# A change to a kernel

A Trainium2 kernel in raw Bass. Each change is traced through the code before it is run; then its result is given, and at the end why.

## The inputs

From the reference program:

~~~python
kernel_name = 'mk_seq_preln_d1_jaxref_r8_752ed8'
~~~

The reference program's inputs, by name, type and shape:

~~~text
L0_attn_x: float32 [8, 512, 128]
L0_attn_W_spec: float32 [128, 128]
L0_attn_W_decay: float32 [128, 64]
L0_attn_b_decay: float32 [64]
L0_attn_freqs: float32 [64]
L0_attn_W_out: float32 [128, 128]
L0_ffn_w_q: float32 [128, 2048]
L0_ffn_bn_gamma: float32 [2048]
L0_ffn_bn_beta: float32 [2048]
L0_ffn_keys: float32 [8, 32, 2, 128]
L0_ffn_down_embed: float32 [1024, 128]
L0_ffn_up_embed: float32 [1024, 128]
~~~

## The kernel

This version passes the check below. Parts that the changes do not touch are left out, as marked.

~~~python
from contextlib import ExitStack
import math
import concourse.bass as bass
from concourse import mybir
ALU = mybir.AluOpType
ACT = mybir.ActivationFunctionType
AX = mybir.AxisListType
F32 = mybir.dt.float32
F16 = mybir.dt.float16
U32 = mybir.dt.uint32
P = 128
D = 128
SEQ = 512
GROUPS = 8
TILES = SEQ // P
NTOK = GROUPS * SEQ
F = 64
H = 8
KD = 128
NK = 32
TOP = 8
HF = 2 * H
LO = 8
CH = TILES * H
COLS = SEQ // 2
EPS = 1e-5
ROUND = 1.5 * 2.0 ** 23
COARSE = 1.5 * 2.0 ** 10
WSCALE = 2.0 ** 14
# ... lines 30 to 32 left out
def wait(eng, sem, value):
    if isinstance(value, int) and value <= 0:
        return
    eng.wait_ge(sem, value)
class Chain:
    def __init__(self, eng, sem):
        self.eng, self.sem, self.n = eng, sem, 0
    def done(self, ins):
        ins.then_inc(self.sem, 1)
        self.n += 1
        return self.n
    def wait(self, n):
        self.eng.wait_ge(self.sem, n)
    def restart(self):
        if self.n:
            self.wait(self.n)
            self.eng.sem_clear(self.sem)
        self.n = 0
def touch(dve, sem, value, cell):
    wait(dve, sem, value)
# ... lines 53 to 63 left out
def active(s, lag):
    return not isinstance(s, int) or 0 <= s - lag < GROUPS
def build(nc, x, w_spec, w_decay, b_decay, freqs, w_out, w_q, bn_gamma, bn_beta, keys, down, up, out):
    with ExitStack() as whole:
        def sb(name, shape, dt=F32, ctx=whole):
            return ctx.enter_context(nc.sbuf_tensor(name, shape, dt))
        def sem(name):
            return whole.enter_context(nc.semaphore(name))
        banks = [whole.enter_context(nc.psum_tensor(f"bank{i}", [P, 512], F32)) for i in range(8)]
        x_sb = sb("x_sb", [P, NTOK])
        xn2T_all = sb("xn2T_all", [P, NTOK])
        ident = sb("ident", [P, P])
        ones = sb("ones", [P, P])
        eps_row = sb("eps_row", [P, TILES])
# ... lines 78 to 86 stand in the diff
                return sb(name, shape, dt, ctx)
            wq_sb = a("wq_sb", [P, HF * KD])
            keys_sb = a("keys_sb", [P, 2, 2, KD])
            down_sb = a("down_sb", [P, LO, D])
            gb_sb = a("gb_sb", [2 * HF, KD])
            wspec = a("wspec", [P, 2 * F])
            wswap = a("wswap", [P, 2 * F])
            wdec = a("wdec", [P, 2 * F])
            wout = a("wout", [P, D])
            woutsw = a("woutsw", [P, D])
            bdec = a("bdec", [P, 1])
            freq = a("freq", [P, 1])
            rates = a("rates", [P, 5])
            sgn = a("sgn", [P, 1])
            pos_t = a("pos_t", [P, SEQ])
            ph = a("ph", [P, 5, SEQ])
            cosT = a("cosT", [P, SEQ])
            sinT = a("sinT", [P, SEQ])
            st1 = a("st1", [P, 2, TILES, 6])
            mv1 = a("mv1", [P, 2, TILES, 2])
            rs1 = a("rs1", [P, 2, TILES])
            xn1 = a("xn1", [P, 2, SEQ])
            xn1T = a("xn1T", [P, 2, SEQ])
            decay = a("decay", [P, 2, SEQ])
            rot1 = a("rot1", [P, 2, SEQ])
            rot2 = a("rot2", [P, 2, SEQ])
            pin = a("pin", [P, 2, SEQ])
            state = a("state", [P, 2, SEQ])
            gcos = a("gcos", [P, 2, SEQ])
            gsin = a("gsin", [P, 2, SEQ])
            st2 = a("st2", [P, 2, TILES, 6])
            mv2 = a("mv2", [P, 2, TILES, 2])
            ve1 = a("ve1", [P, 2, TILES])
            ve2 = a("ve2", [P, 2, TILES])
            rs2 = a("rs2", [P, 2, TILES])
            xn2 = a("xn2", [P, 2, TILES, D + 1])
            zeros = a("zeros", [P, D + 1])
            wqT = a("wqT", [P, HF, P])
# ... lines 125 to 136 stand in the diff
            decay_done, rotated, pin_done, scanned = sem("decay_done"), sem("rotated"), sem("pin_done"), sem("scanned")
            rot_out, out_mm, x1_done = sem("rot_out"), sem("out_mm"), sem("x1_done")
            aggr2, rstd2, xn2_done = sem("aggr2"), sem("rstd2"), sem("xn2_done")
            xn2_psum, xn2T_done, gram_done = sem("xn2_psum"), sem("xn2T_done"), sem("gram_done")
            pool_chain, dve_chain = sem("pool_chain"), sem("dve_chain")
            late_mm, late_ev = sem("late_mm"), sem("late_ev")
            tp1, spec_u, spec_s, dec_p, out_p, tp2, gram_p, late_p = banks
            with nc.Block() as block:
# ... lines 145 to 157 stand in the diff
                    for dst, src in ((gb_sb[0:HF, :], bn_gamma.rearrange("(j k) -> j k", k=KD)),
                                     (gb_sb[HF:2 * HF, :], bn_beta.rearrange("(j k) -> j k", k=KD)),
                                     (keys_sb[:, :, :, :], keys.rearrange("(a h) k p d -> (h k) a p d", a=2)),
                                     (down_sb[:, :, :], down.rearrange("(c l) d -> c l d", l=LO)),
# ... lines 162 to 168 stand in the diff
                    pool.memset(eps_row[:, :], EPS)
                    pool.iota(pos_t[:, :], pattern=[[1, SEQ]], base=0, channel_multiplier=0,
                              allow_small_or_imprecise_dtypes=True).then_inc(tables, 1)
                    pool.memset(zeros[:, :], 0.0)
                    pool.memset(ones[:, :], 1.0)
                    pool.memset(xn2[:, :, :, D:D + 1], 1.0).then_inc(consts, 1)
# ... lines 175 to 180 stand in the diff
                            wait(pool, aggr1, g + 1)
                            chain.wait(chain.done(pool.tensor_tensor(ve1[:, q, :], mv1[:, q, :, 1], eps_row[:, :], ALU.add)))
                            pool.tensor_tensor(rs1[:, q, :], ve1[:, q, :], half_pow[:, 0:TILES], ALU.pow).then_inc(rstd1, 1)
                        if active(s, 1):
                            wait(pool, rotated, g1 + 1)
                            wait(pool, scanned, g1 - 1)
                            pool.tensor_tensor(pin[:, r, :], rot1[:, r, :], rot2[:, r, :], ALU.add).then_inc(pin_done, 1)
                        if active(s, 2):
                            wait(pool, aggr2, g2 + 1)
# ... lines 190 to 221 stand in the diff
                                    dst, src = wqT[:, 4 * n:4 * n + 4, :], late_p[:, :].rearrange("p (j d) -> p j d", d=P)
                                elif n < 6:
                                    dst = keysT[:, (n - 4) * H:(n - 3) * H, :]
                                    src = late_p[:, 0:H * NK].rearrange("p (h k) -> p h k", k=NK)
                                else:
                                    dst, src = downT[:, 4 * (n - 6):4 * (n - 5), :], late_p[:, :].rearrange("p (j d) -> p j d", d=P)
                                act.copy(dst, src).then_inc(late_ev, 1)
                            act.wait_ge(late_mm, 9)
                            act.copy(gbT[:, :], late_p[:, 0:2 * HF]).then_inc(late_ev, 1)
                    steps(act, 3, body)
                @block.vector
                def _(dve):
                    done = [0]
                    def then(ins):
                        ins.then_inc(table_step, 1)
                        done[0] += 1
# ... lines 238 to 261 stand in the diff
                            return x_sb[:, bass.ds(group * SEQ + c * P, P)]
                        if active(s, 0):
                            if isinstance(s, int):
                                dve.wait_ge(x_first, 16)
                            else:
# ... lines 267 to 285 stand in the diff
                                              x_sb[:, bass.ds(g2 * SEQ, SEQ)], ALU.add).then_inc(x1_done, 1)
                            touch(dve, x1_done, g2 + 1, idle[:, 2 * TILES + q:2 * TILES + q + 1])
                            for c in range(TILES):
                                ins = dve.bn_stats(st2[:, q, c, :], tile(g2, c))
                            chain.wait(chain.done(ins))
# ... lines 291 to 303 stand in the diff
                            wait(dve, rot_out, g1 - 1)
                            dve.tensor_tensor_scan(out=state[:, r, :], data0=decay[:, r, :], data1=pin[:, r, :],
                                                   initial=0.0, op0=ALU.mult, op1=ALU.add).then_inc(scanned, 1)
                        if active(s, 2):
                            wait(dve, rstd2, g2 + 1)
                            for c in range(TILES):
                                ins = dve.tensor_scalar(xn2[:, q, c, 0:D], tile(g2, c), mv2[:, q, c, 0:1],
                                                        rs2[:, q, c:c + 1], ALU.subtract, ALU.mult)
                            ins.then_inc(xn2_done, 1)
                        chain.restart()
                    chain = Chain(dve, dve_chain)
                    steps(dve, 3, body)
                @block.tensor
                def _(pe):
                    pe.wait_ge(consts, 2)
                    pe.matmul(gram_p[:, 0:P + 1], zeros[:, 0:P], zeros[:, :], start=True, stop=False)
                    def late_transposes():
                        pe.wait_ge(w_late, W_LATE)
                        for n in range(9):
                            if n:
                                pe.wait_ge(late_ev, n)
                            if n < 4:
                                for j in range(4):
                                    m = pe.transpose(late_p[:, j * P:(j + 1) * P], wq_sb[:, (4 * n + j) * KD:(4 * n + j + 1) * KD], ident[:, :])
                            elif n < 6:
                                for b in range(2):
                                    m = pe.transpose(late_p[:, b * P:(b + 1) * P], keys_sb[:, b, n - 4, :], ident[:, :])
                            elif n < 8:
                                for j in range(4):
                                    m = pe.transpose(late_p[:, j * P:(j + 1) * P], down_sb[:, 4 * (n - 6) + j, :], ident[:, :])
                            else:
                                m = pe.transpose(late_p[:, 0:2 * HF], gb_sb[:, :], ident[0:2 * HF, 0:2 * HF])
# ... lines 336 to 364 stand in the diff
                                pe.matmul(gram_p[:, 0:P + 1], xn2[:, q, c, 0:D], xn2[:, q, c, :], start=False, stop=False)
                            wait(pe, xn2T_done, g2)
# ... lines 367 to 377 stand in the diff
                    def then(ins):
                        ins.then_inc(fold, 1)
                        done[0] += 1
# ... lines 381 to 432 stand in the diff
            idx = a("idx", [P, 2, 2, CH, TOP])
            cand = a("cand", [P, CH, NP])
            ecand = a("ecand", [P, CH, NP])
            top = a("top", [P, CH, TOP])
            posu = a("posu", [P, 2, CH, TOP], U32)
            gap = a("gap", [P, 2, CH, TOP])
            ex = a("ex", [P, CH, TOP])
# ... lines 440 to 447 left out
            whi = a("whi", [P, COLS], F16)
            wlo = a("wlo", [P, COLS], F16)
            half_off = a("half_off", [P, 1])
            X = a("X", [P, P, COLS], F16)
            Yhi = a("Yhi", [P, 2 * LO, COLS], F16)
            Ylo = a("Ylo", [P, 2 * LO, COLS], F16)
            act_g = a("act_g", [P, LO, SEQ])
# ... lines 455 to 461 stand in the diff
            g_mm, g_ev, w_mm, w_ev, wg_done, up_mm = sem("g_mm"), sem("g_ev"), sem("w_mm"), sem("w_ev"), sem("wg_done"), sem("up_mm")
            axis_top, gap_done, exp_done, w_done = sem("axis_top"), sem("gap_done"), sem("exp_done"), sem("w_done")
            e_done, slots_mm = sem("e_done"), sem("slots_mm")
            built, fin = sem("built"), sem("fin")
            NB = 8
            TB = COLS // NB
            half_ready = sem("half_ready")
            with nc.Block() as block:
# ... lines 470 to 476 stand in the diff
                            wait(sp, fin, s - 2 + 1)
                            sp.dma_start(out[bass.ds(s - 2, 1)].rearrange("b (c p) d -> p (b c) d", p=P),
                                         ob[:, q, :].rearrange("p (c d) -> p c d", d=D)).then_inc(out_sent[q], 16)
                    steps(sp, 3, body)
                    for q in range(2):
# ... lines 482 to 488 stand in the diff
                            pe.wait_ge(xs_in[q], xs_count(s, q))
# ... lines 490 to 496 stand in the diff
                                pe.matmul(gp[l % 2][:, :], downT[:, l, :], xn2T_all[:, bass.ds(g2 * SEQ, SEQ)],
                                          start=True, stop=True).then_inc(g_mm, 1)
                            wait(pe, built, g2 + 1)
                            for b in range(NB):
                                wait(pe, w_ev, g2 * NB + max(b - 1, 0))
                                for t in range(b * TB, (b + 1) * TB):
                                    o = wp[b % 2][:, (t % TB) * 2 * LO:(t % TB + 1) * 2 * LO]
                                    pe.matmul(o, X[:, :, t], Yhi[:, :, t], start=True, stop=False)
                                    m = pe.matmul(o, X[:, :, t], Ylo[:, :, t], start=False, stop=True)
                                m.then_inc(w_mm, 1)
                            wait(pe, fin, g2)
                            for c in range(TILES):
                                wait(pe, wg_done, g2 * TILES + c + 1)
# ... lines 510 to 513 left out
                        if active(s, 1):
                            wait(pe, e_done, g1 + 1)
                            wait(pe, w_done, g1 + 1)
                            wait(pe, built, g1)
# ... lines 518 to 526 left out
                def _(act):
                    def body(s, q):
                        g, g2 = s, s - 2
                        if active(s, 0):
                            for c in range(TILES):
                                wait(act, sim_mm[c], g + 1)
                                wait(act, axis_top, g)
                                act.copy(sim[:, c, :, :], simp[c % 2][:, :].rearrange("p (j k) -> p j k", k=NK)).then_inc(sim_ev[c], 1)
                        if active(s, 2):
                            wait(act, wg_done, g2 * TILES)
                            for l in range(LO):
                                wait(act, g_mm, g2 * LO + l + 1)
                                act.activation(act_g[:, l, :], gp[l % 2][:, :], ACT.Gelu_apprx_tanh).then_inc(g_ev, 1)
                            wait(act, up_mm, g2)
                            for b in range(NB):
                                wait(act, w_mm, g2 * NB + b + 1)
                                t0 = (b * TB) % P
                                m2 = b * TB // P
                                dst = wsb[:, :, :].rearrange("p l (m r t) -> p m t r l", m=2, r=2)[:, m2, t0:t0 + TB, :, :]
                                act.copy(dst, wp[b % 2][:, :].rearrange("p (t r l) -> p t r l", r=2, l=LO)).then_inc(w_ev, 1)
                        if active(s, 0):
                            wait(act, gap_done, g + 1)
                            wait(act, w_done, g)
                            act.activation(ex[:, :, :], gap[:, q, :, :], ACT.Exp).then_inc(exp_done, 1)
                    steps(act, 3, body)
                @block.gpsimd
                def _(pool):
# ... lines 554 to 556 left out
                    def body(s, q):
                        g1, g2, r = s - 1, s - 2, 1 - q
                        if active(s, 1):
# ... lines 560 to 562 left out
                            for a0, a1, nb in AROWS:
# ... lines 564 to 567 left out
                                ins = pool.tensor_tensor(o, ia, ib, ALU.add)
# ... lines 569 to 571 left out
                            for c, (pa, pb) in enumerate(PAIRS):
# ... lines 573 to 576 left out
                                src = ecand[:, :, c:c + 1].to_broadcast([P, CH, n])
                                dst = eslot[:, :, :] if c == 0 else e
                                chain.wait(chain.done(pool.tensor_tensor(dst, e, src, ALU.mult)))
                                if c:
                                    ins = pool.tensor_tensor(eslot[:, :, k0:], eslot[:, :, k0:], e, ALU.add)
# ... lines 582 to 592 left out
                    chain = Chain(pool, pool_chain)
                    steps(pool, 3, body)
                @block.vector
                def _(dve):
                    dve.wait_ge(half_ready, 1)
                    chain = Chain(dve, dve_chain)
                    def body(s, q):
# ... lines 600 to 696 left out
~~~

## The check

Each version is built for the chip and then run in the instruction-level simulator with its race detector on. The run must end, and the outputs must be finite and agree with the reference within bounds. A version can fail by a data race, a semaphore race, a deadlock, NaN or inf, wrong values, a read of memory that it has not written, or a refusal by the build. The simulator fills memory that was never written with NaN and refuses most reads of bytes that still belong to an earlier tile. The race detector takes semaphore waits and drains, with what follows from them, as order. Queue order serves between TensorE's matmuls and transposes, except in the row-tile case below; on another engine it does not order a compute instruction's write after an earlier compute instruction's read, whatever the distance. It also counts as data races, when nothing orders them, two engines on one PSUM bank and 32-partition quadrant, reads included; two matmuls from different row tiles of one tiling mode into one bank and quadrant; and two Pool instructions in which different Q7 cores both read or both write the same 16 partitions, the cores being counted from each operand's start partition. A wait on an engine's compute instruction covers its earlier compute instructions. Most reads of SBUF or PSUM bytes last written under another tensor's name are refused, padding included.

## Change 1, to the kernel above

~~~diff
--- before.py
+++ after.py
@@ -78,9 +78,13 @@
         downT = sb("downT", [P, LO, P])
         up_sb = sb("up_sb", [P, LO, D])
         fold_M = sb("fold_M", [P, HF * NK])
-        fold_b = sb("fold_b", [1, HF * NK])
+        fold_b = sb("fold_b", [HF, HF * NK])
+        own_block = sb("own_block", [HF, HF * NK])
+        ident_w = sb("ident_w", [P, P])
+        xs = sb("xs", [P, 2, SEQ])
         idle = sb("idle", [1, 2 * (TILES + 1)])
         half_pow = sb("half_pow", [P, 16])
+        xs_in = [sem("xs_in0"), sem("xs_in1")]
         xr = x.rearrange("b (c p) d -> p (b c) d", p=P)
         with ExitStack() as ctx:
             def a(name, shape, dt=F32):
@@ -125,12 +129,12 @@
             keysT = a("keysT", [P, HF, NK])
             gbT = a("gbT", [P, 2 * HF])
             gram = a("gram", [P, P + 1])
-            prod = a("prod", [P, HF * KD])
-            stat = a("stat", [P, 6, HF])
+            prod = a("prod", [P, HF, P])
+            stat = a("stat", [P, 7, HF])
             normA = a("normA", [P, HF])
             normB = a("normB", [P, HF])
             keysA = a("keysA", [P, HF, NK])
-            x_first, x_rest, w_in, w_late = sem("x_first"), sem("x_rest"), sem("w_in"), sem("w_late")
+            x_first, x_rest, f_in, w_in, w_late = sem("x_first"), sem("x_rest"), sem("f_in"), sem("w_in"), sem("w_late")
             consts, tables, table_step, sines = sem("consts"), sem("tables"), sem("table_step"), sem("sines")
             aggr1, rstd1, xn1_done = sem("aggr1"), sem("rstd1"), sem("xn1_done")
             xn1_psum, xn1T_done, spec_mm, decay_mm = sem("xn1_psum"), sem("xn1T_done"), sem("spec_mm"), sem("decay_mm")
@@ -145,13 +149,8 @@
                 @block.sync
                 def _(sp):
                     sp.dma_start(x_sb[:, 0:2 * SEQ].rearrange("p (t d) -> p t d", d=D), xr[:, 0:2 * TILES, :]).then_inc(x_first, 16)
-                    for dst, src in ((freq[0:F, :], freqs.rearrange("(f a) -> f a", a=1)),
-                                     (freq[F:P, :], freqs.rearrange("(f a) -> f a", a=1)),
-                                     (bdec[0:F, :], b_decay.rearrange("(f a) -> f a", a=1)),
-                                     (bdec[F:P, :], b_decay.rearrange("(f a) -> f a", a=1)),
-                                     (wspec[:, :], w_spec), (wswap[:, 0:F], w_spec[:, F:2 * F]),
-                                     (wswap[:, F:2 * F], w_spec[:, 0:F]), (wdec[:, 0:F], w_decay),
-                                     (wdec[:, F:2 * F], w_decay), (wout[:, :], w_out),
+                    for dst, src in ((wspec[:, :], w_spec), (wswap[:, 0:F], w_spec[:, F:2 * F]),
+                                     (wswap[:, F:2 * F], w_spec[:, 0:F]), (wout[:, :], w_out),
                                      (woutsw[0:F, :], w_out[F:2 * F, :]), (woutsw[F:P, :], w_out[0:F, :])):
                         sp.dma_start(dst, src).then_inc(w_in, 16)
                     sp.dma_start(x_sb[:, 2 * SEQ:].rearrange("p (t d) -> p t d", d=D), xr[:, 2 * TILES:, :]).then_inc(x_rest, 16)
@@ -162,7 +161,8 @@
                                      (up_sb[:, :, :], up.rearrange("(c l) d -> c l d", l=LO)),
                                      (wq_sb[:, :], w_q)):
                         sp.dma_start(dst, src).then_inc(w_late, 16)
-                W_IN, W_LATE = 16 * 12, 16 * 6
+                TABLE_STEPS = 13
+                W_FREQ, W_IN, W_LATE = 16 * 2, 16 * 10, 16 * 6
                 @block.gpsimd
                 def _(pool):
                     pool.memset(half_pow[:, :], -0.5)
@@ -175,6 +175,11 @@
                     pool.wait_ge(consts, 1)
                     pool.affine_select(out=ident[:, :], in_=zeros[:, 0:P], compare_op=ALU.not_equal, fill=1.0,
                                        base=0, pattern=[[-1, P]], channel_multiplier=1).then_inc(consts, 1)
+                    pool.affine_select(out=ident_w[:, :], in_=zeros[:, 0:P], compare_op=ALU.not_equal, fill=WSCALE,
+                                       base=0, pattern=[[-1, P]], channel_multiplier=1)
+                    ob_ = own_block[:, :].rearrange("p (j k) -> p j k", k=NK)
+                    pool.affine_select(out=ob_, in_=ones[0:HF, 0:1].unsqueeze(2).to_broadcast([HF, HF, NK]), compare_op=ALU.is_equal,
+                                       fill=0.0, base=0, pattern=[[-1, HF], [0, NK]], channel_multiplier=1)
                     def body(s, q):
                         g, g1, g2, r = s, s - 1, s - 2, 1 - q
                         if active(s, 0):
@@ -190,32 +195,41 @@
                             chain.wait(chain.done(pool.tensor_tensor(ve2[:, q, :], mv2[:, q, :, 1], eps_row[:, :], ALU.add)))
                             pool.tensor_tensor(rs2[:, q, :], ve2[:, q, :], half_pow[:, 0:TILES], ALU.pow).then_inc(rstd2, 1)
                         if active(s, 1):
+                            if isinstance(s, int) and s == 1:
+                                pool.wait_ge(sines, 2)
                             wait(pool, scanned, g1 + 1)
                             wait(pool, out_mm, g1 - 1)
                             pool.tensor_tensor(gcos[:, r, :], state[:, r, :], cosT[:, :], ALU.mult)
                             pool.tensor_tensor(gsin[:, r, :], state[:, r, :], sinT[:, :], ALU.mult).then_inc(rot_out, 1)
                         chain.restart()
                     chain = Chain(pool, pool_chain)
-                    pool.wait_ge(sines, 2)
                     steps(pool, 3, body)
                 @block.scalar
                 def _(act):
-                    act.wait_ge(table_step, 16)
-                    act.activation(cosT[:, :], ph[:, 1, :], ACT.Sin, scale=6.2831850).then_inc(sines, 1)
-                    act.activation(sinT[:, :], ph[:, 2, :], ACT.Sin, scale=sgn[:, 0:1]).then_inc(sines, 1)
-                    def body(s, q):
-                        g, g2 = s, s - 2
+                    for dst, src, to in ((freq[0:F, :], freqs.rearrange("(f a) -> f a", a=1), f_in),
+                                         (freq[F:P, :], freqs.rearrange("(f a) -> f a", a=1), f_in),
+                                         (wdec[:, 0:F], w_decay, w_in), (wdec[:, F:2 * F], w_decay, w_in),
+                                         (bdec[0:F, :], b_decay.rearrange("(f a) -> f a", a=1), w_in),
+                                         (bdec[F:P, :], b_decay.rearrange("(f a) -> f a", a=1), w_in)):
+                        act.dma_start(dst, src).then_inc(to, 16)
+                    def body(s, q):
+                        g, g1, g2, r = s, s - 1, s - 2, 1 - q
+                        if isinstance(s, int) and s == 1:
+                            act.wait_ge(table_step, TABLE_STEPS)
+                            act.activation(cosT[:, :], ph[:, 1, :], ACT.Sin, scale=6.2831850).then_inc(sines, 1)
+                            act.activation(sinT[:, :], ph[:, 2, :], ACT.Sin, scale=sgn[:, 0:1]).then_inc(sines, 1)
+                            act.wait_ge(w_in, W_IN)
+                        if active(s, 1):
+                            wait(act, decay_mm, g1 + 1)
+                            wait(act, scanned, g1 - 1)
+                            act.activation(decay[:, r, :], dec_p[:, :], ACT.Sigmoid, bias=bdec[:, 0:1]).then_inc(decay_done, 1)
                         if active(s, 0):
                             wait(act, xn1_psum, g + 1)
                             act.copy(xn1T[:, q, :], tp1[:, :]).then_inc(xn1T_done, 1)
                         if active(s, 2):
                             wait(act, xn2_psum, g2 + 1)
                             act.copy(xn2T_all[:, bass.ds(g2 * SEQ, SEQ)], tp2[:, :]).then_inc(xn2T_done, 1)
-                        if active(s, 0):
-                            wait(act, decay_mm, g + 1)
-                            wait(act, scanned, g - 1)
-                            act.activation(decay[:, q, :], dec_p[:, :], ACT.Sigmoid, bias=bdec[:, 0:1]).then_inc(decay_done, 1)
-                        if isinstance(s, int) and s == 1:
+                        if isinstance(s, int) and s == GROUPS:
                             for n in range(8):
                                 act.wait_ge(late_mm, n + 1)
                                 if n < 4:
@@ -238,24 +252,24 @@
                         dve.wait_ge(table_step, done[0])
                     dve.memset(sgn[0:F, :], 6.2831850)
                     dve.memset(sgn[F:P, :], -6.2831850)
-                    dve.wait_ge(w_in, W_IN)
-                    dve.wait_ge(tables, 1)
-                    then(dve.tensor_scalar(rates[:, 0:1], freq[:, :], 0.1, None, ALU.mult))
-                    then(dve.tensor_scalar(rates[:, 1:2], rates[:, 0:1], 1.0 / (2.0 * math.pi), None, ALU.mult))
-                    then(dve.tensor_scalar(rates[:, 2:3], rates[:, 1:2], COARSE, None, ALU.add))
-                    then(dve.tensor_scalar(rates[:, 3:4], rates[:, 2:3], COARSE, None, ALU.subtract))
-                    then(dve.tensor_tensor(rates[:, 4:5], rates[:, 1:2], rates[:, 3:4], ALU.subtract))
-                    then(dve.tensor_scalar(ph[:, 0, :], pos_t[:, :], rates[:, 3:4], None, ALU.mult))
-                    then(dve.tensor_scalar(ph[:, 3, :], ph[:, 0, :], ROUND, None, ALU.add))
-                    then(dve.tensor_scalar(ph[:, 4, :], ph[:, 3, :], ROUND, None, ALU.subtract))
-                    then(dve.tensor_tensor(ph[:, 3, :], ph[:, 0, :], ph[:, 4, :], ALU.subtract))
-                    then(dve.scalar_tensor_tensor(out=ph[:, 0, :], in0=pos_t[:, :], scalar=rates[:, 4:5], in1=ph[:, 3, :],
-                                                  op0=ALU.mult, op1=ALU.add))
-                    for to, shift in ((2, 0.0), (1, 0.25)):
-                        then(dve.tensor_scalar(ph[:, 3, :], ph[:, 0, :], shift, ROUND, ALU.add, ALU.add))
-                        then(dve.tensor_scalar(ph[:, 4, :], ph[:, 3, :], ROUND, None, ALU.subtract))
-                        then(dve.scalar_tensor_tensor(out=ph[:, to, :], in0=ph[:, 0, :], scalar=shift, in1=ph[:, 4, :],
-                                                      op0=ALU.add, op1=ALU.subtract))
+                    def rotation_tables():
+                        dve.wait_ge(f_in, W_FREQ)
+                        dve.wait_ge(tables, 1)
+                        then(dve.tensor_scalar(rates[:, 0:1], freq[:, :], 0.1, None, ALU.mult))
+                        then(dve.tensor_scalar(rates[:, 1:2], rates[:, 0:1], 1.0 / (2.0 * math.pi), None, ALU.mult))
+                        then(dve.tensor_scalar(rates[:, 3:4], rates[:, 1:2], COARSE, COARSE, ALU.add, ALU.subtract))
+                        then(dve.tensor_tensor(rates[:, 4:5], rates[:, 1:2], rates[:, 3:4], ALU.subtract))
+                        then(dve.tensor_scalar(ph[:, 0, :], pos_t[:, :], rates[:, 3:4], None, ALU.mult))
+                        then(dve.tensor_scalar(ph[:, 4, :], ph[:, 0, :], ROUND, ROUND, ALU.add, ALU.subtract))
+                        then(dve.tensor_tensor(ph[:, 3, :], ph[:, 0, :], ph[:, 4, :], ALU.subtract))
+                        then(dve.scalar_tensor_tensor(out=ph[:, 0, :], in0=pos_t[:, :], scalar=rates[:, 4:5], in1=ph[:, 3, :],
+                                                      op0=ALU.mult, op1=ALU.add))
+                        then(dve.tensor_scalar(ph[:, 4, :], ph[:, 0, :], ROUND, ROUND, ALU.add, ALU.subtract))
+                        then(dve.tensor_tensor(ph[:, 2, :], ph[:, 0, :], ph[:, 4, :], ALU.subtract))
+                        then(dve.tensor_scalar(ph[:, 3, :], ph[:, 0, :], 0.25, None, ALU.add))
+                        then(dve.tensor_scalar(ph[:, 4, :], ph[:, 3, :], ROUND, ROUND, ALU.add, ALU.subtract))
+                        then(dve.tensor_tensor(ph[:, 1, :], ph[:, 3, :], ph[:, 4, :], ALU.subtract))
+                        assert done[0] == TABLE_STEPS
                     def body(s, q):
                         g, g1, g2, r = s, s - 1, s - 2, 1 - q
                         def tile(group, c):
@@ -267,19 +281,26 @@
                                 dve.wait_ge(x_rest, 16)
                             for c in range(TILES):
                                 ins = dve.bn_stats(st1[:, q, c, :], tile(g, c))
-                            stats1 = chain.done(ins)
-                        if active(s, 1):
-                            if isinstance(s, int) and s == 1:
-                                dve.wait_ge(sines, 2)
+                            chain.wait(chain.done(ins))
+                            for c in range(TILES):
+                                ins = dve.bn_aggr(mv1[:, q, c, :], st1[:, q, c, :])
+                            ins.then_inc(aggr1, 1)
+                        if isinstance(s, int) and s == 1:
+                            dve.wait_ge(sines, 2)
+                        if active(s, 1):
                             wait(dve, spec_mm, g1 + 1)
                             wait(dve, pin_done, g1 - 1)
                             dve.tensor_tensor(rot1[:, r, :], spec_u[:, :], cosT[:, :], ALU.mult)
                             dve.tensor_tensor(rot2[:, r, :], spec_s[:, :], sinT[:, :], ALU.mult).then_inc(rotated, 1)
                         if active(s, 0):
-                            chain.wait(stats1)
-                            for c in range(TILES):
-                                ins = dve.bn_aggr(mv1[:, q, c, :], st1[:, q, c, :])
-                            ins.then_inc(aggr1, 1)
+                            wait(dve, rstd1, g + 1)
+                            wait(dve, xn1_psum, g - 1)
+                            for c in range(TILES):
+                                ins = dve.tensor_scalar(xn1[:, q, c * P:(c + 1) * P], tile(g, c), mv1[:, q, c, 0:1],
+                                                        rs1[:, q, c:c + 1], ALU.subtract, ALU.mult)
+                            ins.then_inc(xn1_done, 1)
+                        if isinstance(s, int) and s == 0:
+                            rotation_tables()
                         if active(s, 2):
                             wait(dve, out_mm, g2 + 1)
                             dve.tensor_tensor(x_sb[:, bass.ds(g2 * SEQ, SEQ)], out_p[:, :],
@@ -291,13 +312,6 @@
                             for c in range(TILES):
                                 ins = dve.bn_aggr(mv2[:, q, c, :], st2[:, q, c, :])
                             ins.then_inc(aggr2, 1)
-                        if active(s, 0):
-                            wait(dve, rstd1, g + 1)
-                            wait(dve, xn1_psum, g - 1)
-                            for c in range(TILES):
-                                ins = dve.tensor_scalar(xn1[:, q, c * P:(c + 1) * P], tile(g, c), mv1[:, q, c, 0:1],
-                                                        rs1[:, q, c:c + 1], ALU.subtract, ALU.mult)
-                            ins.then_inc(xn1_done, 1)
                         if active(s, 1):
                             wait(dve, pin_done, g1 + 1)
                             wait(dve, decay_done, g1 + 1)
@@ -336,29 +350,28 @@
                             m.then_inc(late_mm, 1)
                     def body(s, q):
                         g, g1, g2, r = s, s - 1, s - 2, 1 - q
+                        if active(s, 1):
+                            if isinstance(s, int) and s == 1:
+                                pe.wait_ge(w_in, W_IN)
+                            wait(pe, xn1T_done, g1 + 1)
+                            wait(pe, rotated, g1)
+                            pe.matmul(spec_u[:, :], wspec[:, :], xn1T[:, r, :], start=True, stop=True)
+                            pe.matmul(spec_s[:, :], wswap[:, :], xn1T[:, r, :], start=True, stop=True).then_inc(spec_mm, 1)
+                            wait(pe, decay_done, g1)
+                            pe.matmul(dec_p[:, :], wdec[:, :], xn1T[:, r, :], start=True, stop=True).then_inc(decay_mm, 1)
+                        if active(s, 2):
+                            wait(pe, rot_out, g2 + 1)
+                            wait(pe, x1_done, g2)
+                            for c in range(TILES):
+                                pe.matmul(out_p[:, c * D:(c + 1) * D], gcos[:, q, c * P:(c + 1) * P], wout[:, :], start=True, stop=False)
+                                m = pe.matmul(out_p[:, c * D:(c + 1) * D], gsin[:, q, c * P:(c + 1) * P], woutsw[:, :], start=False, stop=True)
+                            m.then_inc(out_mm, 1)
                         if active(s, 0):
                             wait(pe, xn1_done, g + 1)
                             wait(pe, xn1T_done, g)
                             for c in range(TILES):
                                 m = pe.transpose(tp1[:, c * P:(c + 1) * P], xn1[:, q, c * P:(c + 1) * P], ident[:, :])
                             m.then_inc(xn1_psum, 1)
-                            if isinstance(s, int) and s == 0:
-                                pe.wait_ge(w_in, W_IN)
-                            wait(pe, xn1T_done, g + 1)
-                            wait(pe, decay_done, g)
-                            pe.matmul(dec_p[:, :], wdec[:, :], xn1T[:, q, :], start=True, stop=True).then_inc(decay_mm, 1)
-                            wait(pe, rotated, g)
-                            pe.matmul(spec_u[:, :], wspec[:, :], xn1T[:, q, :], start=True, stop=True)
-                            pe.matmul(spec_s[:, :], wswap[:, :], xn1T[:, q, :], start=True, stop=True).then_inc(spec_mm, 1)
-                        if isinstance(s, int) and s == 1:
-                            late_transposes()
-                        if active(s, 1):
-                            wait(pe, rot_out, g1 + 1)
-                            wait(pe, x1_done, g1)
-                            for c in range(TILES):
-                                pe.matmul(out_p[:, c * D:(c + 1) * D], gcos[:, r, c * P:(c + 1) * P], wout[:, :], start=True, stop=False)
-                                m = pe.matmul(out_p[:, c * D:(c + 1) * D], gsin[:, r, c * P:(c + 1) * P], woutsw[:, :], start=False, stop=True)
-                            m.then_inc(out_mm, 1)
                         if active(s, 2):
                             wait(pe, xn2_done, g2 + 1)
                             for c in range(TILES):
@@ -367,11 +380,21 @@
                             for c in range(TILES):
                                 m = pe.transpose(tp2[:, c * P:(c + 1) * P], xn2[:, q, c, 0:D], ident[:, :])
                             m.then_inc(xn2_psum, 1)
+                        if isinstance(s, int) and s == GROUPS:
+                            late_transposes()
                     steps(pe, 3, body)
                     pe.matmul(gram_p[:, 0:P + 1], zeros[:, 0:P], zeros[:, :], start=False, stop=True).then_inc(gram_done, 1)
+            fold_t, fold_mean, fold_rs, fold_m, fold_b1, fold_ev = (sem("fold_t"), sem("fold_mean"), sem("fold_rs"),
+                                                                    sem("fold_m"), sem("fold_b1"), sem("fold_ev"))
             fold = sem("fold")
-            fold_t, fold_e, fold_m, fold_rs, fold_ev = sem("fold_t"), sem("fold_e"), sem("fold_m"), sem("fold_rs"), sem("fold_ev")
+            PER = 3
+            SETS = [(b, range(b * PER, min((b + 1) * PER, HF))) for b in range((HF + PER - 1) // PER)]
             with nc.Block() as block:
+                @block.sync
+                def _(sp):
+                    sp.wait_ge(xn2T_done, GROUPS)
+                    for q in range(2):
+                        sp.dma_start(xs[:, q, :], xn2T_all[:, q * SEQ:(q + 1) * SEQ]).then_inc(xs_in[q], 16)
                 @block.vector
                 def _(dve):
                     done = [0]
@@ -381,52 +404,58 @@
                         dve.wait_ge(fold, done[0])
                     dve.wait_ge(gram_done, 1)
                     then(dve.tensor_scalar(gram[:, :], gram_p[:, 0:P + 1], 1.0 / NTOK, None, ALU.mult))
-                    for n in range(4):
-                        dve.wait_ge(fold_t, n + 1)
-                        ins = dve.tensor_tensor(prod[:, n * 512:(n + 1) * 512], banks[n][:, :], wq_sb[:, n * 512:(n + 1) * 512], ALU.mult)
-                        ins.then_inc(fold, 1)
-                        done[0] += 1
-                    dve.wait_ge(fold_e, 1)
-                    sq, mean = banks[4][:, 0:HF], banks[4][:, HF:2 * HF]
-                    then(dve.tensor_copy(stat[:, 0, :], mean))
-                    then(dve.tensor_tensor(stat[:, 1, :], stat[:, 0, :], stat[:, 0, :], ALU.mult))
-                    then(dve.tensor_tensor(stat[:, 2, :], sq, stat[:, 1, :], ALU.subtract))
-                    then(dve.tensor_scalar(stat[:, 3, :], stat[:, 2, :], 0.0, EPS, ALU.max, ALU.add))
+                    for b, js in SETS:
+                        dve.wait_ge(fold_t, b + 1)
+                        ins = dve.tensor_tensor(prod[:, js[0]:js[-1] + 1, :],
+                                                banks[b][:, 0:len(js) * (P + 1)].rearrange("p (j d) -> p j d", d=P + 1)[:, :, 0:P],
+                                                wqT[:, js[0]:js[-1] + 1, :], ALU.mult)
+                    then(ins)
+                    then(dve.tensor_reduce(stat[:, 1, :], prod[:, :, :], AX.X, ALU.add))
+                    dve.wait_ge(fold_mean, 1)
+                    then(dve.tensor_tensor(stat[:, 2, :], stat[:, 0, :], stat[:, 0, :], ALU.mult))
+                    then(dve.tensor_tensor(stat[:, 3, :], stat[:, 1, :], stat[:, 2, :], ALU.subtract))
+                    then(dve.tensor_scalar(stat[:, 4, :], stat[:, 3, :], 0.0, EPS, ALU.max, ALU.add))
                     dve.wait_ge(fold_rs, 1)
-                    then(dve.tensor_tensor(normA[:, :], stat[:, 4, :], gbT[:, 0:HF], ALU.mult))
-                    then(dve.tensor_tensor(stat[:, 5, :], stat[:, 0, :], normA[:, :], ALU.mult))
-                    dve.tensor_tensor(normB[:, :], gbT[:, HF:2 * HF], stat[:, 5, :], ALU.subtract).then_inc(fold, 1)
+                    then(dve.tensor_tensor(normA[:, :], stat[:, 5, :], gbT[:, 0:HF], ALU.mult))
                     dve.tensor_tensor(keysA[:, :, :], keysT[:, :, :], normA[:, :].unsqueeze(2).to_broadcast([P, HF, NK]),
                                       ALU.mult).then_inc(fold, 1)
+                    done[0] += 1
+                    then(dve.tensor_tensor(stat[:, 6, :], stat[:, 0, :], normA[:, :], ALU.mult))
+                    then(dve.tensor_tensor(normB[:, :], gbT[:, HF:2 * HF], stat[:, 6, :], ALU.subtract))
+                    assert done[0] == 10
+                    dve.wait_ge(fold_b1, 1)
+                    dve.tensor_tensor(fold_b[:, :], banks[6][0:HF, :], own_block[:, :], ALU.mult).then_inc(fold_ev, 1)
                 @block.gpsimd
                 def _(pool):
-                    pool.wait_ge(fold, 9)
-                    pool.tensor_tensor(stat[:, 4, :], stat[:, 3, :], half_pow[:, :], ALU.pow).then_inc(fold_rs, 1)
+                    pool.wait_ge(fold, 6)
+                    pool.tensor_tensor(stat[:, 5, :], stat[:, 4, :], half_pow[:, :], ALU.pow).then_inc(fold_rs, 1)
                 @block.tensor
                 def _(pe):
                     pe.wait_ge(fold, 1)
-                    for n in range(4):
-                        pe.matmul(banks[n][:, :], gram[:, 0:P], wq_sb[:, n * 512:(n + 1) * 512], start=True, stop=True).then_inc(fold_t, 1)
+                    for b, js in SETS:
+                        for k, j in enumerate(js):
+                            m = pe.matmul(banks[b][:, k * (P + 1):(k + 1) * (P + 1)], wq_sb[:, j * KD:(j + 1) * KD], gram[:, :],
+                                          start=True, stop=True)
+                        m.then_inc(fold_t, 1)
+                    pe.wait_ge(fold, 8)
+                    pe.wait_ge(fold_mean, 1)
                     for j in range(HF):
-                        pe.matmul(banks[4][:, HF + j:HF + j + 1], wq_sb[:, j * KD:(j + 1) * KD], gram[:, P:P + 1], start=True, stop=True)
-                    pe.wait_ge(fold, 5)
-                    for j in range(HF):
-                        m = pe.matmul(banks[4][:, j:j + 1], prod[:, j * KD:(j + 1) * KD], ones[:, 0:1], start=True, stop=True)
-                    m.then_inc(fold_e, 1)
-                    pe.wait_ge(fold, 13)
-                    for j in range(HF):
-                        pe.matmul(banks[5][:, j * NK:(j + 1) * NK], wqT[:, j, :], keysA[:, j, :], start=True, stop=True)
-                        m = pe.matmul(banks[6][0:1, j * NK:(j + 1) * NK], normB[:, j:j + 1], keysT[:, j, :], start=True, stop=True)
+                        m = pe.matmul(banks[5][:, j * NK:(j + 1) * NK], wqT[:, j, :], keysA[:, j, :], start=True, stop=True)
                     m.then_inc(fold_m, 1)
+                    pe.wait_ge(fold, 10)
+                    pe.matmul(banks[6][0:HF, :], normB[:, :], keysT[:, :, :].rearrange("p j k -> p (j k)"), start=True, stop=True).then_inc(fold_b1, 1)
                 @block.scalar
                 def _(act):
+                    for b, js in SETS:
+                        act.wait_ge(fold_t, b + 1)
+                        ins = act.copy(stat[:, 0, js[0]:js[-1] + 1],
+                                       banks[b][:, 0:len(js) * (P + 1)].rearrange("p (j d) -> p j d", d=P + 1)[:, :, P])
+                    ins.then_inc(fold_mean, 1)
                     act.wait_ge(fold_m, 1)
-                    act.copy(fold_M[:, :], banks[5][:, :])
-                    act.copy(fold_b[:, :], banks[6][0:1, :]).then_inc(fold_ev, 1)
+                    act.copy(fold_M[:, :], banks[5][:, :]).then_inc(fold_ev, 1)
         with ExitStack() as ctx:
             def a(name, shape, dt=F32):
                 return sb(name, shape, dt, ctx)
-            xs = a("xs", [P, 2, SEQ])
             sim = a("sim", [P, TILES, HF, NK])
             best = a("best", [P, 2, CH, TOP])
             bidx = a("bidx", [P, 2, CH, TOP], U32)
@@ -455,7 +484,6 @@
             wsb = a("wsb", [P, LO, SEQ])
             ob = a("ob", [P, 2, SEQ])
             simp, gp, wp, slot_p, up_p = banks[0:2], banks[2:4], banks[4:6], banks[6], banks[7]
-            xs_in = [sem("xs_in0"), sem("xs_in1")]
             out_sent = [sem("out_sent0"), sem("out_sent1")]
             sim_mm = [sem(f"sim_mm{c}") for c in range(TILES)]
             sim_ev = [sem(f"sim_ev{c}") for c in range(TILES)]
@@ -470,7 +498,7 @@
                 @block.sync
                 def _(sp):
                     def body(s, q):
-                        if active(s, 0):
+                        if not isinstance(s, int) or 2 <= s < GROUPS:
                             wait(sp, sim_mm[TILES - 1], s - 1)
                             sp.dma_start(xs[:, q, :], xn2T_all[:, bass.ds(s * SEQ, SEQ)]).then_inc(xs_in[q], 16)
                         if active(s, 2):
@@ -482,7 +510,7 @@
                         sp.wait_ge(out_sent[q], 16 * GROUPS // 2)
                 @block.tensor
                 def _(pe):
-                    pe.wait_ge(fold_ev, 1)
+                    pe.wait_ge(fold_ev, 2)
                     def body(s, q):
                         g, g1, g2 = s, s - 1, s - 2
                         if active(s, 0):
@@ -490,7 +518,7 @@
                             for c in range(TILES):
                                 wait(pe, sim_ev[(c + 2) % TILES], g + 1 if c >= 2 else g)
                                 pe.matmul(simp[c % 2][:, :], xs[:, q, c * P:(c + 1) * P], fold_M[:, :], start=True, stop=False)
-                                pe.matmul(simp[c % 2][:, :], ones[0:1, :], fold_b[:, :], start=False, stop=True).then_inc(sim_mm[c], 1)
+                                pe.matmul(simp[c % 2][:, :], ones[0:HF, :], fold_b[:, :], start=False, stop=True).then_inc(sim_mm[c], 1)
                         if active(s, 2):
                             for l in range(LO):
                                 wait(pe, g_ev, g2 * LO + max(l - 1, 0))
~~~

### Trace

1. Hunks in order.
   - `fold_b` grows to 16 partitions; `own_block`, `ident_w`, `xs` and `xs_in` become whole-kernel names.
   - `prod` becomes [P, 16, 128], `stat` gets 7 rows, `f_in` is new.
   - Six small loads move to the scalar queue; `W_FREQ`, `W_IN` and `TABLE_STEPS` are set.
   - Pool gets two `affine_select`s and a later `sines` wait.
   - ACT does decay one step late, and the late evacuations move to s == 8.
   - DVE: fused table steps inside `rotation_tables()`, and a reordered body.
   - PE: spectral and decay matmuls lag 1, output matmul lags 2, late transposes at s == 8.
   - Fold block: banks 0 to 5 hold sets of three heads with a mean column. DVE takes products, ACT takes means, and bank 6 holds all bias rows.
   - Phase 3: first two `xs` loads dropped, `fold_ev` wait is 2, the bias matmul uses 16 rows.

2. Load counts. `w_in`: sync issues wspec, wswap twice, wout and woutsw twice, which is 6. ACT issues wdec twice and bdec twice, which is 4. The total of 160 equals `W_IN = 16 * 10`. `f_in` gets 2 loads, 32. Each wait asks for the full total, so no partial fill can satisfy it.

3. Table steps. The `then` calls write rates 0, 1, 3, 4; ph 0, 4, 3, 0; ph 4, 2; ph 3, 4, 1: 13 in all, which matches `TABLE_STEPS`. Each waits for the one before. `sgn` is set earlier on DVE, and ACT's wait for 13 covers it. The fused `ROUND, ROUND` pair rounds in the fp32 ALU between operations, as the Trainium skill's Vector engine page gives fp32 internal compute. The phases stay within half a turn.

4. Does the reordered pipeline block? At s=0, DVE raises `aggr1` to 1, Pool answers `rstd1` 1, and DVE writes xn1 and then builds the tables. PE transposes and ACT copies xn1T (`xn1T_done` 1). At s=1, PE sees `xn1T_done` 1 and `w_in` 160 and issues spec and dec. ACT passes `table_step` 13, gives `sines` 2 and then `decay_done` 1. DVE passes `sines`, gives `rotated` 1, and Pool gives `pin_done` 1. DVE scans, and Pool gives `rot_out` 1. At s=2, PE's output matmul waits for `rot_out` 1, which is present, and `out_mm` 1 frees DVE. `aggr2`, `rstd2`, `xn2_done` and `xn2_psum` follow. At s=8, ACT does decay for group 7 and copies xn2T for group 6, then enters the late loop in pairs with PE. At s=9, PE needs `rot_out` 8, whose inputs do not depend on the late loop. No cycle forms.

5. Are the double buffers safe? Overwriting xn1T[q] for group g follows `xn1_psum` g+1. PE raises that after its matmuls on group g-1, so those on g-2 are done. `dec_p` is guarded by `wait(pe, decay_done, g1)` and `spec_u`/`spec_s` by `wait(pe, rotated, g1)`. `out_p` is guarded by `wait(pe, x1_done, g2)`, and gcos by `out_mm` g1-1. bn_aggr overwrites mv1[q] after the chain wait on this step's bn_stats, and that wait covers the older xn1 reads. These close.

6. Pool constants. `zeros` and `ones` precede the instruction that raises `consts` to 1, which Pool waits for. `own_block` keeps 1 where p - j is 0, a block diagonal. `ident_w` has no reader in the printed lines. SBUF growth is 2.5 KiB in phase 3; its full total cannot be formed, since several buffers are left out.

7. Fold PE part. SETS are heads 0-2, 3-5, 6-8, 9-11, 12-14 and 15 in banks 0 to 5. Three outputs of 129 columns are 387 fp32, inside a bank. Each matmul is a complete group, so a later start clears bits that nothing needs. Out[k, d] times wqT summed over d is the second moment, and column 128 is the mean. The values are right.

8. Fold counts. gram 1, prod 2, reduce 3, square 4, subtract 5, max/add 6. Pool waits for 6. Then normA 7, keysA 8, stat6 9, normB 10. The assert of 10 holds. PE's rewrite of bank 5 waits for `fold` 8 and `fold_mean` 1, so both readers of set 5 are finished by then.

9. Do the two readers of banks 0 to 5 meet? DVE runs `dve.wait_ge(fold_t, b + 1)` and then a `tensor_tensor` whose input is `banks[b][:, 0:len(js) * (P + 1)]` with columns 0:P. ACT runs `act.wait_ge(fold_t, b + 1)` and then `act.copy(stat[:, 0, ...], banks[b]...[:, :, P])`. For b=0 both are released by the same increment, `fold_t` 1. ACT waits on nothing DVE raises in this loop. DVE first waits on `fold_mean` after the product loop and the reduce, which is after its reads. So in bank 0, all four quadrants, the DVE read and the ACT read have no order either way. The same holds for b=1 through b=5. The columns differ, but the Trainium skill's PSUM page says that ScalarE read with VectorE read on one bank and quadrant collides even on disjoint columns. The check counts reads against reads too.

10. Remaining places. The bias rows in `banks[6][0:HF, :]` are written by PE and read only by DVE after `fold_b1`. `fold_ev` gets one increment from ACT and one from DVE, and PE waits for the sum of 2. `xs` is written under its own name after `xn2T_done` 8, and `xs_in[q]` reaches 16 as before. The s=2 load waits for `sim_mm[3]` at 1. The bias matmul contracts 16 rows of ones with the masked `fold_b`, giving the right row sum. These close.

11. Weighing. The pipeline reorder, the counts and the algebra hold on the printed lines. The one fault is in the fold block: DVE and ACT both read banks 0 to 5, released by the same `fold_t` value, with no semaphore between them. It does not depend on timing for a detector that, between two engines, takes only waits and drains, with what follows from them, as order. The unseen phase 3 space total is a lesser doubt. The forecast is a data race report on a PSUM bank shared by the vector and scalar reads, bank 0 first.

Verdict before the run: it fails with a data race (chance of passing: 5 in 100).

### Result

The version failed with a data race.

~~~text
PsumBankConflict: PSUM bank conflict (core 0): Activation READ(bank0) and the earlier DVE READ(bank0) both use PSUM bank 0, partitions 0-31, and nothing orders them: the earlier instruction is DVE instruction #249 and engine Activation is only synchronized with DVE instructions through #248.
Prior Instruction I-792 : DVE TensorTensor wait:S[fold_t]>=1 out=[dt.float32@prod_set:[[2048, 128], [1, 384]]] in=[dt.float32@bank0_set:[[512, 128], [129, 3], [1, 128]], dt.float32@wqT_set:[[2048, 128], [1, 384]]] op=AluOpType.mult 
Current Instruction I-869 : ACT TensorCopy wait:S[fold_t]>=1 out=[dt.float32@stat_set:[[112, 128], [1, 3]]] in=[dt.float32@bank0_set+128:[[512, 128], [129, 3]]] 
~~~

## Trying a fix

Step 9 found this fault. The prior instruction, DVE TensorTensor I-792 (#249), and the current one, ACT TensorCopy I-869, both read `bank0` behind `fold_t` >= 1. ACT is ordered only through DVE #248. A repair can order the two readers in all six banks; `fold` 2 marks the last product.

~~~diff
--- before.py
+++ after.py
@@ -447,6 +447,6 @@
                 @block.scalar
                 def _(act):
+                    act.wait_ge(fold, 2)
                     for b, js in SETS:
-                        act.wait_ge(fold_t, b + 1)
                         ins = act.copy(stat[:, 0, js[0]:js[-1] + 1],
                                        banks[b][:, 0:len(js) * (P + 1)].rearrange("p (j d) -> p j d", d=P + 1)[:, :, P])
~~~

`fold` reaches 2 with DVE's last product, which follows `fold_t` 6, so ACT starts after all six DVE reads and all PE writes. DVE asks for `fold_mean` only after the reduce, so no cycle forms. Increment 3 follows DVE's own wait for 2 and cannot race the new wait. No count or space changes. The remaining risk is a second fault that the first hid, in the fold tail or in the third phase, where many lines are left out. Chance of passing: 85 in 100.

The patched version passed the check.

The pass confirms that one wait on `fold` removes the conflict in all six banks. The patched version was not run on a chip. It cures the fault but adds more order than needed: ACT's copy from `banks[0]` now waits for DVE's product from `banks[5]`, so the product loop and the mean copies no longer overlap on different banks. "all PE writes" is too wide: PE writes `banks[5]` and `banks[6]` later.

## Why change 1 failed

The deciding rule is in the PSUM page of the Trainium skill and in the check: two engines on one bank and quadrant at the same time collide, read against read and at disjoint columns included, and the check counts such a pair as a race where nothing orders it. In the earlier kernel's fold block the mean had its own columns in `banks[4]`, and only DVE read that bank there. On a chip the failing version would be exposed too: that page measured ScalarE read with VectorE read raising `PSUM_COLLISION` and returning wrong data when they overlap. No run here shows whether these short reads overlap.

The trace in hindsight. The forecast of the data race was right, by the right cause; step 9 decided it. Recounted: 6 + 4 loads give 160, the table steps are 13, the `fold` steps reach 10, the sets take at most 3 × 129 = 387 columns, and the phase 3 growth is 2048 + 512 bytes per partition, 2.5 KiB, since `xs` was already allocated there. The pass of the patched version, which keeps the reordered pipeline, the load counts and the 16-row bias, bears out steps 4, 5 and 10 in the check, and its build settles the space doubt of step 6.

To carry over. When a change has a second engine use a PSUM bank and quadrant, check that semaphore waits or drains, with what follows from them, order the two engines' accesses there, reads included; disjoint columns and a shared producer wait do not order them.
